# A change to a kernel

A Trainium2 kernel in raw Bass. Each change is traced through the code before it is run; then its result is given, and at the end why.

## The inputs

From the reference program:

~~~python
kernel_name = 'mk_decoder_preln_d1_seqx_r4_9d57a5'
~~~

The reference program's inputs, by name, type and shape:

~~~text
x: float32 [8, 256, 1024]
ctx_4096: float32 [8, 256, 1024]
L0_attn_Win: float32 [128, 1024]
L0_attn_bin: float32 [128]
L0_attn_ln1_w: float32 [4, 128]
L0_attn_ln1_b: float32 [4, 128]
L0_attn_phz_re: float32 [4, 128]
L0_attn_phz_im: float32 [4, 128]
L0_attn_lc_re: float32 [4, 128]
L0_attn_lc_im: float32 [4, 128]
L0_attn_sc_lin: float32 [4, 128]
L0_attn_ln2_w: float32 [4, 128]
L0_attn_ln2_b: float32 [4, 128]
L0_attn_W1: float32 [4, 512, 128]
L0_attn_b1: float32 [4, 512]
L0_attn_W2: float32 [4, 128, 512]
L0_attn_b2: float32 [4, 128]
L0_attn_lnl_w: float32 [128]
L0_attn_lnl_b: float32 [128]
L0_attn_Wout: float32 [1024, 128]
L0_attn_bout: float32 [1024]
L0_xattn_conv_w: float32 [1, 2, 7]
L0_xattn_bn_gamma: float32 [1]
L0_xattn_bn_beta: float32 [1]
L0_ffn_gate_w: float32 [1024, 8]
L0_ffn_expert_w: float32 [8, 1024, 1024]
~~~

## The kernel

This version passes the check below. Parts that the changes do not touch are left out, as marked.

~~~python
from contextlib import ExitStack
import concourse.bass as bass
from concourse import mybir
F32 = mybir.dt.float32
I32 = mybir.dt.int32
U32 = mybir.dt.uint32
BF16 = mybir.dt.bfloat16
ALU = mybir.AluOpType
ACT = mybir.ActivationFunctionType
AX = mybir.AxisListType
ds = bass.ds
P = 128
# ... lines 13 to 19 left out
def decoder_kernel(nc, x, ctx_map, w_in, b_in, ln1_w, ln1_b, phz_re, phz_im, lc_re, lc_im, sc_lin, ln2_w, ln2_b,
                   w1, b1, w2, b2, lnl_w, lnl_b, w_out, b_out, conv_w, bn_gamma, bn_beta, gate_w, expert_w, out):
    B, S, D = x.shape
    DM = w_in.shape[0]
    NL = ln1_w.shape[0]
    FF = w1.shape[1]
    E = gate_w.shape[1]
    N = B * S
    NT = N // P
    KD = D // P
    FT = FF // P
    CW = BANK
    CH = N // CW
# ... lines 33 to 51 left out
    with ctx:
# ... lines 53 to 65 left out
        bank = [ctx.enter_context(nc.psum_tensor(f"bank{i}", [P, BANK], F32)) for i in range(8)]
        ident = sb("ident", [P, P])
        ones = sb("ones", [P, P])
# ... lines 69 to 94 left out
        w1raw = in_t(FF).rearrange("p (t m) -> p t m", t=FT)
# ... lines 96 to 175 left out
        def products(pe, t):
            for n in range(2):
# ... lines 178 to 184 left out
                nc.tensor.matmul(to, ident[:, :], X[:, t, cols], start=False, stop=True).then_inc(o2_mm, 1)
# ... lines 186 to 189 left out
        VISITS = NL * CH
        FINAL = VISITS + CH
# ... lines 192 to 223 left out
        e_stat, e_mean, e_ve, e_rt, e_bc, e_bcs, e_h = (sem(n) for n in ("e_stat", "e_mean", "e_ve", "e_rt", "e_bc", "e_bcs", "e_h"))
# ... lines 225 to 231 left out
        w2c = [in_sel(FT, P) for _ in range(2)]
        cs = [in_sel(P) for _ in range(2)]
        b1f = [in_sel(FT) for _ in range(2)]
# ... lines 235 to 249 left out
        hid = Xf[:, 0:2 * FT * CW].rearrange("p (q t n) -> p q t n", q=2, t=FT)
# ... lines 251 to 253 left out
        BC1, BC2, ZB, OB, HD, SMALL, TURN = 0, 1, 2, 3, (4, 5), 6, 7
# ... lines 255 to 259 left out
        act1, a_turn, b_turn, scanned, a_back, b_back, z_mm, h_mid = (sem(n) for n in ("act1", "a_turn", "b_turn", "scanned", "a_back", "b_back", "z_mm", "h_mid"))
        hid_mm, hid_act, o_mm, h_out = (sem(n) for n in ("hid_mm", "hid_act", "o_mm", "h_out"))
        def chunk(buf, v):
            return buf[:, (v % CH) * CW:(v % CH + 1) * CW]
        def by_seq(buf, v):
            return chunk(buf, v).rearrange("p (b s) -> p b s", b=BPC)
        def par(v, k):
            return layer_par[:, v // CH, k:k + 1]
# ... lines 268 to 281 left out
        def prepared(s):
            p, step = divmod(s + 3, CH)
            return [(0, 0), (0, 1), (0, 2)] if s == -2 else [(p, step)] if 0 < p < NL and step < 3 else []
        with nc.Block() as block:
            @block.sync
            def _(sp):
# ... lines 288 to 320 left out
                sp.dma_start(bout_b, b_out.rearrange("(a d) -> a d", a=1).to_broadcast([P, D])).then_inc(ld_bout, 16)
# ... lines 322 to 328 left out
                sp.dma_start(convw[:, :], conv_w.rearrange("a c j -> a (c j)").to_broadcast([P, 2 * TAPS])).then_inc(ld_misc, 16)
                sp.dma_start(bn_gb[:, 0:1], bn_gamma.rearrange("(a d) -> a d", a=1).to_broadcast([P, 1])).then_inc(ld_misc, 16)
                sp.dma_start(bn_gb[:, 1:2], bn_beta.rearrange("(a d) -> a d", a=1).to_broadcast([P, 1])).then_inc(ld_misc, 16)
# ... lines 332 to 342 left out
                sp.wait_ge(o_mm, VISITS)
# ... lines 344 to 346 left out
            def _(pool):
# ... lines 348 to 355 left out
                def doubled(m):
                    cb = c_m.unsqueeze(2).to_broadcast([P, NL, m])
                    sb_ = s_m.unsqueeze(2).to_broadcast([P, NL, m])
# ... lines 359 to 379 left out
                def power(v, ve_done, done):
                    pool.wait_ge(ve_done, v + 1)
                    g.tensor_tensor(rs[:, v % CH, :], ve[:, v % CH, :], neg_half[:, 0:TPC], ALU.pow).then_inc(done, 1)
                def turn_in(v):
                    hold(pool, act1, v + 1)
                    g.tensor_tensor(by_seq(b_buf, v), by_seq(yn, v), sin_t[:, v // CH:v // CH + 1, :].to_broadcast([P, BPC, S]), ALU.mult).then_inc(b_turn, 1)
                def turn_out(v):
                    hold(pool, scanned, v + 1)
                    g.tensor_tensor(by_seq(b_buf, v), by_seq(b_buf, v), sin_t[:, v // CH:v // CH + 1, :].to_broadcast([P, BPC, S]), ALU.mult).then_inc(b_back, 1)
# ... lines 389 to 433 left out
                g.memset(ident[:, :], 0.0).then_inc(const_ready, 1)
                g.memset(ones[:, :], 1.0).then_inc(const_ready, 1)
# ... lines 436 to 441 left out
                g.affine_select(out=ident[:, :], in_=ident[:, :], compare_op=ALU.not_equal, fill=1.0, base=0,
# ... lines 443 to 448 left out
                g.iota(io_slot, [[1, SLOTS]], base=0, channel_multiplier=0).then_inc(const_ready, 1)
                g.iota(io_rev, [[0, NT], [-1, E]], base=E, channel_multiplier=0).then_inc(const_ready, 1)
                g.iota(io_step, [[0, E], [P, NT]], base=0, channel_multiplier=0).then_inc(const_ready, 1)
                g.iota(io_tok, [[P, NT]], base=1, channel_multiplier=1).then_inc(const_ready, 1)
                g.iota(io_spare, [[0, 1]], base=N + 1, channel_multiplier=1).then_inc(const_ready, 1)
                g.iota(io_part, [[0, 1]], base=0, channel_multiplier=1).then_inc(const_ready, 1)
                g.memset(cos_t[:, :, 0:1], 1.0)
                g.memset(sin_t[:, :, 0:1], 0.0).then_inc(tab_pool, 1)
                pool.wait_ge(set_dve, 17)
                g.tensor_tensor(tmp[:, 8, :], tmp[:, 6, :], pos_half[:, 0:NL], ALU.pow).then_inc(set_pool, 1)
                g.tensor_tensor(tmp[:, 9, :], tmp[:, 6, :], neg_half[:, 0:NL], ALU.pow).then_inc(set_pool, 1)
                for dst, val in ((c_low, LOW), (c_width, HIGH - LOW), (c_one, 1.0), (c_aim, AIM_S), (c_inv, -1.0)):
                    ins = g.memset(dst, val)
                ins.then_inc(sel_pool, 1)
                pool.wait_ge(set_dve, 20)
                for s in range(FIRST, SLOTS_END):
                    if 0 <= s + 4 < CH:
                        power_x(s + 4)
                    if s < -1:
                        for m in range(*((0, 4), (4, 7), (7, 8))[s + 4]):
                            doubled(1 << m)
                    if 0 <= s + 2 < FINAL:
                        power(s + 2, ve1, rt1)
                    if s > 0 and starts(s, 4) is not None:
                        third_threshold(starts(s, 4))
                    if starts(s, 5) is not None:
                        other_end(starts(s, 5))
                        last_threshold(starts(s, 5))
                    if 0 <= s + 1 < VISITS:
                        turn_out(s + 1)
                    if 0 <= s < VISITS:
                        power(s, ve2, rt2)
                    if 0 <= s + 2 < VISITS:
                        turn_in(s + 2)
                    if s == 0:
                        third_threshold(0)
                    if starts(s, 2) is not None:
                        first_thresholds(starts(s, 2))
            @block.tensor
            def _(pe):
                in_turn = [[]]
                def turn_free():
                    for done, n in in_turn[0]:
                        pe.wait_ge(done, n)
                def variance(v, first, done):
                    for i in range(TPC):
                        mm = nc.tensor.matmul(var_at(v, first)[:, i:i + 1], chunk(sq, v)[:, i * P:(i + 1) * P], inv_col[:, :], start=True, stop=True)
                    mm.then_inc(done, 1)
                def spread(v, to, done):
                    for i in range(TPC):
                        mm = nc.tensor.matmul(bank[to][:, i * P:(i + 1) * P], rs[:, v % CH, i:i + 1].to_broadcast([P, P]), ident[:, :], start=True, stop=True)
                    mm.then_inc(done, 1)
                def var_first(v):
                    pe.wait_ge(sq1, v + 1)
                    if v >= 1:
                        pe.wait_ge(ve1, v)
                    if 3 <= v < VISITS + 3:
                        pe.wait_ge(ve2, v - 2)
                    if v >= 1:
                        pe.wait_ge(b1_set, min(max(v - 2, 0) // CH, NL - 1) + 1)
                    variance(v, True, var1)
                def spread_first(v):
                    pe.wait_ge(rt1, v + 1)
                    if v >= 1:
                        pe.wait_ge(yn1, v)
                    else:
                        pe.wait_ge(wo_set, 4)
                    spread(v, BC1, bc1)
                def var_second(v):
                    pe.wait_ge(sq2, v + 1)
                    pe.wait_ge(ve1, v + 3)
                    variance(v, False, var2)
                def spread_second(v):
                    pe.wait_ge(rt2, v + 1)
                    if v >= 1:
                        pe.wait_ge(yn2, v)
                    spread(v, BC2, bc2)
                def z(v):
                    pe.wait_ge(cs_set, v // CH + 1)
                    pe.wait_ge(a_back, v + 1)
                    pe.wait_ge(b_back, v + 1)
                    if v >= 1:
                        pe.wait_ge(h_mid, v)
                    nc.tensor.matmul(bank[ZB][:, :], cs[v // CH % 2], chunk(a_buf, v), start=True, stop=False)
                    nc.tensor.matmul(bank[ZB][:, :], cs[v // CH % 2], chunk(b_buf, v), start=False, stop=True).then_inc(z_mm, 1)
                def hidden(v):
                    pe.wait_ge(w1_s, v // CH + 1)
                    pe.wait_ge(yn2, v + 1)
                    for t in range(FT):
                        if v * FT + t >= 2:
                            pe.wait_ge(hid_act, v * FT + t - 1)
                        nc.tensor.matmul(bank[HD[t % 2]][:, :], w1s[v // CH % 2][:, t * P:(t + 1) * P], chunk(yn, v), start=True, stop=True).then_inc(hid_mm, 1)
                def back(v, first, last):
                    if first == 0:
                        pe.wait_ge(w2_set, v // CH + 1)
                        if v >= 1:
                            pe.wait_ge(h_out, v)
                        pe.wait_ge(h_mid, v + 1)
                        nc.tensor.matmul(bank[OB][:, :], ident[:, :], chunk(H, v), start=True, stop=False)
                    for t in range(first, last):
                        pe.wait_ge(hid_act, v * FT + t + 1)
                        mm = nc.tensor.matmul(bank[OB][:, :], w2c[v // CH % 2][:, t, :], hid[:, v % 2, t, :], start=False, stop=(t == FT - 1))
                    if last == FT:
                        mm.then_inc(o_mm, 1)
                def fill(b, n):
                    if n == 0:
                        for h in range(CT):
                            pe.wait_ge(ctx_in[b % 2][h], (b // 2) * 16 + 16)
                    turn_free()
                    for k in (2 * n, 2 * n + 1):
                        for h in range(CT):
                            mm = nc.tensor.transpose(bank[TURN][:, (k % 2) * S + h * P:(k % 2) * S + (h + 1) * P],
                                                     cin(b, h)[:, k * P:(k + 1) * P], ident[:, :])
                    mm.then_inc(ctx_tp, 1)
                    in_turn[0] = [(ctx_set, 4 * b + n + 1)]
                def prepare(p, step):
                    if step == 0:
                        pe.wait_ge(w1_in, p * 16 + 16)
                        turn_free()
                        for t in range(FT):
                            mm = nc.tensor.transpose(bank[TURN][:, t * P:(t + 1) * P], w1raw[:, t, :], ident[:, :])
                        mm.then_inc(w1_tp, 1)
                        in_turn[0] = [(w1_u, p + 1), (w1_s, p + 1)]
                    if step == 1:
                        pe.wait_ge(w2_in, p * 16 + 16)
                        turn_free()
                        for t in range(FT):
                            mm = nc.tensor.matmul(bank[TURN][:, t * P:(t + 1) * P], w2raw[:, t * P:(t + 1) * P], center[:, :], start=True, stop=True)
                        mm.then_inc(w2_tp, 1)
                        in_turn[0] = [(w2_set, p + 1)]
                    if step == 2:
                        pe.wait_ge(w1_u, p + 1)
                        pe.wait_ge(ve1 if p == 0 else ve2, max(CH * p, 1))
# ... lines 582 to 587 stand in the diff
                        if t >= 1:
                            pe.wait_ge(emb_tpev, 2 * t + h - 1)
                        for j in range(4):
                            k = 4 * h + j
                            mm = nc.tensor.transpose(bank[HD[h]][:, j * P:(j + 1) * P], x_row(t)[:, k * P:(k + 1) * P], ident[:, :])
                        mm.then_inc(emb_tp, 1)
                def embedded(t):
                    q, u = divmod(t, TPC)
                    if u == 0 and q > 0:
                        pe.wait_ge(e_h, q)
                    pe.wait_ge(emb_tpev, 2 * t + 2)
                    for k in range(KD):
                        mm = nc.tensor.matmul(bank[OB][:, u * P:(u + 1) * P], win_t[:, k, :], x_t[t % 2][:, k, :], start=(k == 0), stop=(k == KD - 1))
                    mm.then_inc(emb_mm, 1)
                def embed(q):
                    for u in range(TPC):
                        t = q * TPC + u
                        if t + 1 < NT:
                            x_turned(t + 1)
                        embedded(t)
                    pe.wait_ge(e_rt, q + 1)
                    if q > 0:
                        pe.wait_ge(e_bcs, q)
                    spread(q, ZB, e_bc)
                pe.wait_ge(const_ready, 10)
                pe.wait_ge(ld_rows, 14 * 16)
                nc.tensor.transpose(bank[0][:, 0:59], rows_raw[0:59, :], ident[0:59, 0:59]).then_inc(set_pe, 1)
                pe.wait_ge(set_dve, 4)
                nc.tensor.matmul(bank[1][:, 0:NL], center[:, :], layer_par[:, :, B2], start=True, stop=True)
                nc.tensor.matmul(bank[1][:, NL:NL + 1], center[:, :], block_par[:, 0:1], start=True, stop=True).then_inc(set_pe, 1)
                pe.wait_ge(win_cent, 4)
                for t in range(KD):
                    mm = nc.tensor.matmul(bank[2 + t // 4][:, (t % 4) * P:(t % 4 + 1) * P], nat[:, 0, t * P:(t + 1) * P], center[:, :], start=True, stop=True)
                mm.then_inc(set_pe, 1)
                x_turned(0)
                pe.wait_ge(set_act, 2)
                for s in range(FIRST, SLOTS_END):
                    b0, h0 = batch_at(s, 0)
                    if 0 <= s + 4 < CH:
                        embed(s + 4)
                    if s == -4:
                        pe.wait_ge(ld_wout, 16)
                        pe.wait_ge(set_dve, 30)
                        for t in range(KD):
                            mm = nc.tensor.transpose(bank[t // 4][:, (t % 4) * P:(t % 4 + 1) * P], wo_raw[:, t * P:(t + 1) * P], ident[:, :])
                        mm.then_inc(wo_tp, 1)
                    if s == -3:
                        pe.wait_ge(wo_set, 2)
                        for n in range(2):
                            mm = nc.tensor.matmul(bank[n][:, :], block_par[:, 2:3].to_broadcast([P, P]), wo_t[:, n * BANK:(n + 1) * BANK], start=True, stop=True)
                        mm.then_inc(bo_mm, 1)
                    if 0 <= s - 1 < VISITS:
                        hidden(s - 1)
                    if 0 <= s + 2 < FINAL:
                        spread_first(s + 2)
                    if 0 <= s - 1 < VISITS:
                        back(s - 1, 0, 2)
                    if 0 <= s < VISITS:
                        var_second(s)
                    if 0 <= s - 1 < VISITS:
# ... lines 648 to 667 stand in the diff
                    products(pe, t)
                pe.wait_ge(off_set, 4)
                turn_free()
                nc.tensor.matmul(bank[TURN][:, 0:1], ones[:, :], off_any[:, 0:1], start=True, stop=True).then_inc(off_mm, 1)
            @block.scalar
            def _(act):
                a = nc.scalar
                def square(v, done):
                    a.activation(chunk(sq, v), chunk(H, v), ACT.Square).then_inc(done, 1)
                def last(v):
                    act.wait_ge(o_mm, v + 1)
                    a.activation(chunk(sq, v), bank[OB][:, :], ACT.Square, bias=par(v, B2)).then_inc(sq1, 1)
                    a.activation(chunk(H, v), bank[OB][:, :], ACT.Identity, bias=par(v, B2)).then_inc(h_out, 1)
                def silu(v):
                    act.wait_ge(yn1, v + 1)
                    a.activation(chunk(yn, v), chunk(yn, v), ACT.Silu, scale=par(v, LN1W), bias=par(v, LN1B)).then_inc(act1, 1)
                def hidden(v):
                    act.wait_ge(b1_set, v // CH + 1)
                    for t in range(FT):
                        if v >= 2:
                            act.wait_ge(o_mm, v - 1)
                        act.wait_ge(hid_mm, v * FT + t + 1)
                        a.activation(hid[:, v % 2, t, :], bank[HD[t % 2]][:, :], ACT.Silu, bias=b1f[v // CH % 2][:, t:t + 1]).then_inc(hid_act, 1)
                def copies(b, n):
                    if b >= KEPT:
                        hold(act, masked_out, (b - KEPT) * KD + 2 * n + 2)
                    act.wait_ge(ctx_tp, 4 * b + n + 1)
                    a.activation(tile_y(b, slice(2 * n, 2 * n + 2)), bank[TURN][:, :].rearrange("p (k s) -> p k s", k=2), ACT.Copy,
                                 scale=-1.0).then_inc(ctx_set, 1)
                def count(b, at, sums, done, first, last):
                    for i in range(first, last):
                        out_ = unread[:, i, :] if b == 0 and done is not s2_sum else signs(b, i)
                        a.activation(out_, tile_y(b, i), ACT.Sign, bias=at[b % 2][:, i:i + 1], accum_out=sums[b % 2][:, i:i + 1]).then_inc(done, 1)
                def count_low(b, first, last):
                    hold(act, t0_set, b + 1)
                    count(b, t_lo, s_lo, s0_sum, first, last)
                def count_high(b, first, last):
                    hold(act, s0_sum, b * (2 * KD) + KD + first)
                    count(b, t_hi, s_hi, s0_sum, first, last)
                def count_third(b, first, last):
                    hold(act, t1_set, b + 1)
                    hold(act, s0_sum, b * (2 * KD) + 2 * KD)
                    count(b, t_1, s_1, s1_sum, first, last)
                def count_last(b, first, last):
                    hold(act, t2_set, b + 1)
                    hold(act, s1_sum, b * KD + KD)
                    if b >= 2:
                        hold(act, picked, 4 * (b - 1))
                    count(b, t_2, s_2, s2_sum, first, last)
                def prepare(p, step):
                    if step == 0:
                        act.wait_ge(w1_s, p + 1)
                        if p > 0:
                            hold(act, b1_mm, p)
                        a.copy(w1u, bank[TURN][:, :]).then_inc(w1_u, 1)
                    if step == 1:
                        if p >= 2:
                            hold(act, o_mm, (p - 1) * CH)
                        act.wait_ge(w2_tp, p + 1)
                        a.copy(w2c[p % 2].rearrange("p t m -> p (t m)"), bank[TURN][:, :]).then_inc(w2_set, 1)
                def x_copies(q):
                    for t in range(q * TPC, (q + 1) * TPC):
                        for h in range(2):
                            if t >= 2:
                                act.wait_ge(emb_mm, t - 1)
                            act.wait_ge(emb_tp, 2 * t + h + 1)
                            a.copy(x_t[t % 2][:, 4 * h:4 * h + 4, :], bank[HD[h]][:, :].rearrange("p (k n) -> p k n", k=4)).then_inc(emb_tpev, 1)
                    act.wait_ge(e_bc, q + 1)
                    a.copy(chunk(sq, q), bank[ZB][:, :]).then_inc(e_bcs, 1)
                act.wait_ge(set_pe, 3)
                for n in range(2):
                    a.copy(win_t[:, 4 * n:4 * n + 4, :].rearrange("p k m -> p (k m)"), bank[2 + n][:, :]).then_inc(set_act, 1)
                act.wait_ge(set_dve, 18)
                a.activation(layer_par[:, :, RHO], tmp[:, 10, :], ACT.Tanh).then_inc(set_act, 1)
                for s in range(FIRST, SLOTS_END):
                    b0, h0 = batch_at(s, 0)
                    if 0 <= s + 4 < CH:
                        x_copies(s + 4)
                    if s == -4:
                        act.wait_ge(wo_tp, 1)
# ... lines 748 to 770 left out
                    if 0 <= s - 1 < VISITS:
                        hidden(s - 1)
                    if 0 <= s < VISITS:
# ... lines 774 to 786 left out
                    if 0 <= s + 2 < VISITS:
# ... lines 788 to 794 left out
                    if 0 <= s - 1 < VISITS:
# ... lines 796 to 801 left out
            def _(dve):
                v_ = nc.vector
                def turn_in(v):
                    hold(dve, act1, v + 1)
                    v_.tensor_tensor(by_seq(a_buf, v), by_seq(yn, v), cos_t[:, v // CH:v // CH + 1, :].to_broadcast([P, BPC, S]), ALU.mult).then_inc(a_turn, 1)
                def scan(v):
# ... lines 808 to 811 left out
                    rho = par(v, RHO).to_broadcast([P, S])
# ... lines 813 to 817 left out
                def turn_out(v):
                    hold(dve, scanned, v + 1)
                    v_.tensor_tensor(by_seq(a_buf, v), by_seq(a_buf, v), cos_t[:, v // CH:v // CH + 1, :].to_broadcast([P, BPC, S]), ALU.mult).then_inc(a_back, 1)
                def middle(v):
                    dve.wait_ge(z_mm, v + 1)
                    v_.tensor_tensor(chunk(H, v), chunk(H, v), bank[ZB][:, :], ALU.add).then_inc(h_mid, 1)
                def plus_eps(v, first, var_done, done):
                    dve.wait_ge(var_done, v + 1)
                    v_.tensor_scalar(ve[:, v % CH, :], var_at(v, first), EPS, None, ALU.add).then_inc(done, 1)
                def scale(v, src, bc_done, done):
                    if v >= CH:
                        hold(dve, h_out, v - CH + 1)
# ... lines 830 to 862 left out
                def pick(b):
# ... lines 864 to 869 left out
                    v_.tensor_tensor(chosen, iota_lane[:, 0:WINDOW].unsqueeze(1).to_broadcast([P, KD, WINDOW]),
                                     rank[e].unsqueeze(2).to_broadcast([P, KD, WINDOW]), ALU.is_equal).then_inc(picked, 1)
# ... lines 872 to 901 left out
                def prepare(p, step):
                    if step == 0:
                        if p >= 2:
                            dve.wait_ge(hid_mm, (p - 1) * CH * FT)
                        dve.wait_ge(w1_tp, p + 1)
                        v_.tensor_scalar(w1s[p % 2], bank[TURN][:, :], layer_par[:, p, LN2W:LN2W + 1], None, ALU.mult).then_inc(w1_s, 1)
                        if p >= 2:
                            dve.wait_ge(z_mm, (p - 1) * CH)
                        v_.tensor_scalar(cs[p % 2], center[:, :], layer_par[:, p, SCL:SCL + 1], None, ALU.mult).then_inc(cs_set, 1)
                    if step == 2:
                        if p >= 2:
                            dve.wait_ge(hid_act, (p - 1) * CH * FT)
                        dve.wait_ge(b1_mm, p + 1)
                        v_.tensor_tensor(b1f[p % 2], bank[SMALL][:, 32:32 + FT], layer_par[:, p, B1:B1 + FT], ALU.add).then_inc(b1_set, 1)
# ... lines 916 to 928 left out
                    hold(dve, e_mean, q * TPC + TPC)
                    v_.tensor_scalar(ve[:, q, :], mv[:, :, 1], EPS, None, ALU.add).then_inc(e_ve, 1)
                def embedded(q):
                    dve.wait_ge(emb_mm, q * TPC + TPC)
                    dve.wait_ge(e_bcs, q + 1)
                    v_.tensor_tensor(chunk(H, q), bank[OB][:, :], chunk(sq, q), ALU.mult).then_inc(e_h, 1)
                    hold(dve, e_h, q + 1)
                    v_.tensor_scalar(chunk(H, q), chunk(H, q), block_par[:, 0:1], None, ALU.add).then_inc(emb_ev, 1)
                n_band = [0]
                def banded(ins):
                    n_band[0] += 1
                    ins.then_inc(tab_dve, 1)
                    dve.wait_ge(tab_dve, n_band[0])
                def taps(c):
                    if c == 0:
                        dve.wait_ge(ld_misc, NMISC * 16)
                    banded(v_.tensor_scalar(band[:, c, :], ewide[:, 0:3 * P], convw[:, c * TAPS:c * TAPS + 1], None, ALU.mult))
                    for j in range(1, TAPS):
                        w_ = convw[:, c * TAPS + j:c * TAPS + j + 1]
                        banded(v_.scalar_tensor_tensor(band[:, c, :], ewide[:, j:j + 3 * P], w_, band[:, c, :], ALU.mult, ALU.add))
                dve.wait_ge(const_ready, 17)
                link(v_.tensor_scalar(center[:, :], ident[:, :], -1.0 / P, None, ALU.add))
                dve.wait_ge(set_pe, 1)
                link(v_.tensor_copy(layer_par[:, :, 0:6], bank[0][:, 0:24].rearrange("p (k l) -> p l k", k=6)))
                link(v_.tensor_copy(layer_par[:, :, B1:B1 + FT], bank[0][:, 40:56].rearrange("p (l t) -> p l t", l=NL)))
                link(v_.tensor_copy(block_par[:, 0:3], bank[0][:, 56:59]))
                link(v_.tensor_copy(ph[:, :, :], bank[0][:, 24:40].rearrange("p (k l) -> p k l", k=4)))
                dve.wait_ge(ld_win, 16)
                v_.bn_stats(st6[:, 0, 0:6], nat[:, 0, 0:BANK]).then_inc(win_cent, 1)
                v_.bn_stats(st6[:, 0, 6:12], nat[:, 0, BANK:D]).then_inc(win_cent, 1)
                dve.wait_ge(win_cent, 2)
                v_.bn_aggr(mv[:, 0, :], st6[:, 0, :]).then_inc(win_cent, 1)
                dve.wait_ge(win_cent, 3)
                v_.tensor_scalar(nat[:, 0, :], nat[:, 0, :], mv[:, 0, 0:1], None, ALU.subtract).then_inc(win_cent, 1)
                re, im, lr, li = (ph[:, k, :] for k in range(4))
                t_re, t_im, t_max, t_inv, t_a, t_b, t_q, t_z, t_sq, t_rsq, t_r, c_m, s_m, t_c, t_s = (tmp[:, k, :] for k in range(15))
                link(v_.scalar_tensor_tensor(t_re, re, -1.0, re, ALU.mult, ALU.max))
                link(v_.scalar_tensor_tensor(t_im, im, -1.0, im, ALU.mult, ALU.max))
                link(v_.tensor_tensor(t_max, t_re, t_im, ALU.max))
                link(v_.tensor_scalar(t_inv, t_max, 1e-37, None, ALU.max))
                link(v_.reciprocal(t_inv, t_inv))
                link(v_.tensor_tensor(t_a, re, t_inv, ALU.mult))
                link(v_.tensor_tensor(t_b, im, t_inv, ALU.mult))
                link(v_.tensor_scalar(t_z, t_max, 0.0, None, ALU.is_equal))
                link(v_.tensor_tensor(t_a, t_a, t_z, ALU.add))
                link(v_.tensor_tensor(t_c, t_a, t_a, ALU.mult))
                link(v_.tensor_tensor(t_s, t_b, t_b, ALU.mult))
                link(v_.tensor_tensor(t_q, t_c, t_s, ALU.add))
                dve.wait_ge(set_pool, 2)
                link(v_.tensor_tensor(t_r, t_max, t_sq, ALU.mult))
                assert n_link[0] == 18
                link(v_.tensor_tensor(c_m, t_a, t_rsq, ALU.mult))
                link(v_.tensor_tensor(s_m, t_b, t_rsq, ALU.mult))
                x_stats(0)
                link(v_.tensor_tensor(t_re, lr, t_a, ALU.mult))
                link(v_.tensor_tensor(t_im, li, t_b, ALU.mult))
                link(v_.tensor_tensor(t_re, t_re, t_im, ALU.subtract))
                link(v_.tensor_tensor(layer_par[:, :, UR0], t_re, t_rsq, ALU.mult))
                link(v_.tensor_tensor(t_re, lr, t_b, ALU.mult))
                link(v_.tensor_tensor(t_im, li, t_a, ALU.mult))
                link(v_.tensor_tensor(t_re, t_re, t_im, ALU.add))
                link(v_.scalar_tensor_tensor(layer_par[:, :, UI0], t_re, -1.0, t_rsq, ALU.mult, ALU.mult))
                dve.wait_ge(set_pe, 2)
                link(v_.tensor_copy(layer_par[:, :, B2], bank[1][:, 0:NL]))
                link(v_.tensor_copy(block_par[:, 0:1], bank[1][:, NL:NL + 1]))
                assert n_link[0] == 30
                link(v_.tensor_copy(iota_lane[:, :], io_lane))
                link(v_.tensor_copy(iota_slot[:, :], io_slot))
                link(v_.tensor_copy(rev_e[:, :, :], io_rev))
                link(v_.tensor_copy(step_t[:, :, :], io_step))
                link(v_.tensor_copy(tok1[:, :], io_tok))
                link(v_.tensor_copy(spare[:, :], io_spare))
                link(v_.tensor_scalar(io_part, io_part, 5, None, ALU.logical_shift_right))
                link(v_.tensor_copy(quarter[:, :], io_part))
                link(v_.tensor_scalar(later_t[:, :], step_t[:, :, :].rearrange("p e t -> p (e t)"), 0.0, None, ALU.is_gt))
                for s in range(FIRST, SLOTS_END):
                    b1, h1 = batch_at(s, 1)
                    b7, h7 = batch_at(s, 7)
                    b9, h9 = batch_at(s, 9)
                    if 0 <= s + 2 < FINAL:
# ... lines 1009 to 1016 stand in the diff
                        if p > 0 and step == 0:
# ... lines 1018 to 1023 stand in the diff
                            means(b1)
                    if 0 <= s + 1 < VISITS:
                        scan(s + 1)
                    if 0 <= s < VISITS:
                        plus_eps(s, False, var2, ve2)
                    if b7 is not None:
                        greatest(b7, h7, 0)
                    if 0 <= s + 2 < FINAL:
                        scale(s + 2, BC1, bc1, yn1)
                    if 0 <= s + 1 < VISITS:
                        turn_out(s + 1)
                    if b9 is not None:
                        mask(b9, h9)
                    if b7 is not None:
                        taken(b7, h7)
                    if b7 is not None:
                        greatest(b7, h7, 1)
                        if h7 == 1:
                            pick(b7)
                    if 0 <= s + 4 < CH:
                        embedded(s + 4)
                    if s == -4:
                        dve.wait_ge(wo_ev, 2)
                        for n in range(2):
                            v_.tensor_scalar(wout_t[:, n * BANK:(n + 1) * BANK], bank[n][:, :], block_par[:, 1:2], None, ALU.mult).then_inc(wo_set, 1)
                    if s == -3:
                        dve.wait_ge(bo_mm, 1)
                        dve.wait_ge(ld_bout, 16)
                        for n in range(2):
                            v_.tensor_tensor(bout_b[:, n * BANK:(n + 1) * BANK], bank[n][:, :], bout_b[:, n * BANK:(n + 1) * BANK], ALU.add).then_inc(wo_set, 1)
                    for p, step in prepared(s):
                        if p == 0 or step == 2:
                            prepare(p, step)
                    if 0 <= s < VISITS:
                        scale(s, BC2, bc2, yn2)
                    if s in (0, 1):
                        taps(s)
                    if s == 2:
                        split_bias()
                hold(dve, masked_out, B * KD)
                v_.tensor_scalar(off, m_cnt, -float(KC), None, ALU.add).then_inc(off_set, 1)
                hold(dve, off_set, 1)
                v_.tensor_tensor(off, off, off, ALU.mult).then_inc(off_set, 1)
                hold(dve, off_set, 2)
                v_.tensor_reduce(off_one, off, AX.X, ALU.max).then_inc(off_set, 1)
                hold(dve, off_set, 3)
                v_.tensor_scalar(off_any, off_one, 0.25, None, ALU.is_gt).then_inc(off_set, 1)
                hold(dve, off_mm, 1)
                v_.tensor_copy(off_i[:, :], bank[TURN][:, 0:1]).then_inc(off_set, 1)
        free = TPC * D
        cin_all = Xf[:, free:free + CT * D].rearrange("p (h l) -> p h l", h=CT)
        WA = S + PADS
        w_all = Xf[:, free + CT * D:free + CT * D + KD * WA].rearrange("p (i s) -> p i s", i=KD)
        assert free + CT * D + KD * WA <= 3 * free
        top_all = Xf[:, 3 * free:3 * free + KD * 8].rearrange("p (i s) -> p i s", i=KD)
        all_in, all_tp, all_w, all_max, all_rep, all_mask = (sem(n) for n in ("all_in", "all_tp", "all_w", "all_max", "all_rep", "all_mask"))
        with nc.Block() as block:
            @block.sync
            def _(sp):
                missed = sp.value_load(off_i[0:1, 0:1], min_val=0, max_val=P)
                with sp.If(missed > 0):
                    sp.sem_inc(all_tp, 1)
                    with sp.Fori(0, B) as b:
                        sp.wait_ge(all_tp, b + 1)
                        sp.dma_start(cin_all, ctx_map[ds(b, 1), :, :].rearrange("a (h p) l -> p (a h) l", p=P)).then_inc(all_in, 16)
            @block.tensor
            def _(pe):
                missed = pe.value_load(off_i[0:1, 0:1], min_val=0, max_val=P)
                with pe.If(missed > 0):
                    with pe.Fori(0, B) as b:
                        pe.wait_ge(all_in, b * 16 + 16)
                        pe.wait_ge(all_w, b * 5 + 1)
                        for k in range(KD):
                            for h in range(CT):
                                mm = nc.tensor.transpose(bank[k // 2][:, (k % 2) * S + h * P:(k % 2) * S + (h + 1) * P],
                                                         cin_all[:, h, k * P:(k + 1) * P], ident[:, :])
                        mm.then_inc(all_tp, 1)
            @block.vector
            def _(dve):
                v = nc.vector
# ... lines 1104 to 1245 left out
        def weighted(k, j):
            return nc.vector.tensor_tensor(of_prob[k][:, :, j, 0:SLOTS], at_slot[k][:, :, 0:SLOTS], piece[j][:, k, :].unsqueeze(2).to_broadcast([P, NT, SLOTS]), ALU.mult)
# ... lines 1248 to 1275 left out
        with nc.Block() as block:
# ... lines 1277 to 1311 left out
            def _(pe):
                def turned(t):
                    b, u = divmod(t, CT)
                    pe.wait_ge(ln_out, t + 1)
                    for j in range(KU):
                        if b > 0 and u == 0:
                            pe.wait_ge(t_set, (b - 1) * KD + 2 * j + 2)
                        for k in (2 * j, 2 * j + 1):
                            at = (k % 2) * S + u * P
                            mm = nc.tensor.transpose(bank[TB[j]][:, at:at + P], ring[u][:, k * P:(k + 1) * P], ident[:, :])
# ... lines 1322 to 1345 left out
                nc.tensor.matmul(bank[1][:, 0:2], ones[:, :], gsum[:, :], start=True, stop=True).then_inc(g_pe, 1)
                pe.wait_ge(g_dve, 6)
                nc.tensor.matmul(bank[6][:, 0:2], ones[:, :], gsum[:, :], start=True, stop=True).then_inc(g_pe, 1)
                first_part(pe, 2, KU, KD)
                first_part(pe, 3, 0, KU)
                def back(b):
                    for n in range(2):
                        wait_gated(pe, b, n)
                        for h in range(CT):
                            if b > 0:
                                pe.wait_ge(x2_done, 4 * (b - 1) + 2 * n + h + 1)
                            for j in range(KU):
                                mm = nc.tensor.transpose(bank[BACK[2 * h + n]][:, j * P:(j + 1) * P], T[:, n * KU + j, b * S + h * P:b * S + (h + 1) * P], ident[:, :])
                            mm.then_inc(back_mm, 1)
                def first_turned(c):
                    pe.wait_ge(p1_cp, c + 1)
                    for u in range(GROUP // P):
                        t = c * (GROUP // P) + u
                        mm = nc.tensor.transpose(bank[P1_BANK][:, t * E:(t + 1) * E], by_expert[c % 2][:, u * P:(u + 1) * P], ident[0:E, 0:E])
# ... lines 1365 to 1377 left out
                nc.tensor.matmul(bank[P1_BANK][:, NT * E:NT * E + E], ones[:, :], g_part, start=True, stop=True).then_inc(gs_mm, 1)
# ... lines 1379 to 1391 left out
                nc.tensor.matmul(bank[TOTAL][:, 0:E], ones[:, :], prefix[:, :, NT - 1], start=True, stop=True).then_inc(r_pe, 1)
                nc.tensor.matmul(bank[PLACE][:, 0:NT * E], upto_neg[:, :], flat(either), start=True, stop=False)
                nc.tensor.matmul(bank[PLACE][:, 0:NT * E], ones[:, :], flat(prefix), start=False, stop=True).then_inc(r_pe, 1)
# ... lines 1395 to 1407 left out
            def _(act):
# ... lines 1409 to 1462 left out
                for k in range(QK):
                    a.copy(sel[:, k, :].rearrange("p (i b) -> p i b", i=QK), ident[:, k * QP:(k + 1) * QP].unsqueeze(1).to_broadcast([P, QK, QP])).then_inc(r_sel, 1)
                a.copy(lane_row, iota_lane[:, :]).then_inc(r_sel, 1)
                a.activation(tile_base, step_t[:, 0, :].unsqueeze(2).to_broadcast([P, NT, WIDE]), ACT.Copy, scale=float(QK)).then_inc(r_sel, 1)
# ... lines 1467 to 1471 left out
            def _(dve):
# ... lines 1473 to 1524 left out
                link(v.tensor_tensor(z[:, :, :], z[:, :, :], gmean[:, :].unsqueeze(2).to_broadcast([P, 2, KD * B]), ALU.subtract))
# ... lines 1526 to 1530 left out
                link(v.tensor_tensor(z[:, :, :], z[:, :, :], grs[:, :].unsqueeze(2).to_broadcast([P, 2, KD * B]), ALU.mult))
# ... lines 1532 to 1542 left out
                def over_e(ap):
                    return ap.unsqueeze(2).to_broadcast([P, NT, E])
                def over_t(ap):
                    return ap.unsqueeze(1).to_broadcast([P, NT, E])
# ... lines 1547 to 1616 left out
                route(v.tensor_tensor(full[:, :, :], step_t[:, :, :], bank[TOTAL][:, 0:E].unsqueeze(2).to_broadcast([P, E, NT]), ALU.is_lt))
                route(v.tensor_reduce(need[:, :], full[:, :, :], AX.X, ALU.add))
                route(v.tensor_tensor_scan(end, ones[:, 0:E], need[:, :], 0.0, ALU.mult, ALU.add))
                dve.wait_ge(r_pe, 2)
                route(v.scalar_tensor_tensor(place[:, :, :], begin.unsqueeze(1).to_broadcast([P, NT, E]), float(P),
                                             bank[PLACE][:, 0:NT * E].rearrange("p (e t) -> p t e", e=E), ALU.mult, ALU.add))
                route(v.tensor_tensor(hot[:, :, :, :], hot[:, :, :, :], place[:, :, :].unsqueeze(1).to_broadcast([P, 2, NT, E]), ALU.mult))
# ... lines 1624 to 1629 left out
                for k in range(2):
                    route(v.tensor_tensor(at_slot[k][:, :, 0:SLOTS], iota_slot[:, :].unsqueeze(1).to_broadcast([P, NT, SLOTS]),
                                          slot_i[:, k, :].unsqueeze(2).to_broadcast([P, NT, SLOTS]), ALU.is_equal))
# ... lines 1633 to 1668 left out
        with nc.Block() as block:
# ... lines 1670 to 1763 left out
            def _(dve):
# ... lines 1765 to 1786 left out
                weigh(dve, v.tensor_tensor(past[:, :, :], iota_slot[:, :].unsqueeze(1).to_broadcast([P, E, SLOTS]),
                                      end.unsqueeze(2).to_broadcast([P, E, SLOTS]), ALU.is_ge))
# ... lines 1789 to 1859 left out
~~~

## The check

Each version is built for the chip and then run in the instruction-level simulator with its race detector on. The run must end, and the outputs must be finite and agree with the reference within bounds. A version can fail by a data race, a semaphore race, a deadlock, NaN or inf, wrong values, a read of memory that it has not written, or a refusal by the build. The simulator fills memory that was never written with NaN and refuses most reads of bytes that still belong to an earlier tile.

## Change 1, to the kernel above

~~~diff
--- before.py
+++ after.py
@@ -582,6 +582,12 @@
                         for t in range(FT):
                             mm = nc.tensor.matmul(bank[SMALL][:, 32 + t:33 + t], w1u[:, t * P:(t + 1) * P], layer_par[:, p, LN2B:LN2B + 1], start=True, stop=True)
                         mm.then_inc(b1_mm, 1)
+                dense = ones[:, :].bitcast(BF16).unsqueeze(1).to_broadcast([P, 2, 2 * P])
+                def keep_busy(s, n):
+                    if 0 <= s - 1 < VISITS:
+                        pe.wait_ge(hid_act, s * FT)
+                        for i in range(n):
+                            nc.tensor.matmul(bank[HD[0]][:, :].rearrange("p (a n) -> p a n", a=2), ident[:, :].bitcast(BF16)[:, 0:P], dense, start=(i == 0), stop=(i == n - 1))
                 def x_turned(t):
                     pe.wait_ge(x_in[t % RING], (t // RING) * 16 + 16)
                     for h in range(2):
@@ -648,20 +654,23 @@
                         back(s - 1, 2, FT)
                     if b0 is not None:
                         fill(b0, 2 * h0)
+                    keep_busy(s, 2)
                     for p, step in prepared(s):
                         if p > 0 and step == 2:
                             prepare(p, step)
                     if 0 <= s < VISITS:
                         spread_second(s)
+                    if 0 <= s + 1 < VISITS:
+                        z(s + 1)
+                    keep_busy(s, 3)
                     if b0 is not None:
                         fill(b0, 2 * h0 + 1)
                     for p, step in prepared(s):
                         if p == 0 or step < 2:
                             prepare(p, step)
+                    keep_busy(s, 2)
                     if 0 <= s + 3 < FINAL:
                         var_first(s + 3)
-                    if 0 <= s + 1 < VISITS:
-                        z(s + 1)
                 pe.wait_ge(yn1, FINAL)
                 pe.wait_ge(b_split, 12)
                 for t in range(EARLY):
@@ -1009,8 +1018,6 @@
                         plus_eps(s + 2, True, var1, ve1)
                     if 0 <= s + 5 < CH:
                         x_stats(s + 5)
-                    if 0 <= s < VISITS:
-                        middle(s)
                     if 0 <= s + 1 < VISITS:
                         turn_in(s + 1)
                     for p, step in prepared(s - 1):
@@ -1018,6 +1025,8 @@
                             prepare(p, step)
                     if b7 is not None:
                         without_under(b7, h7)
+                    if 0 <= s < VISITS:
+                        middle(s)
                     if b1 is not None:
                         stats(b1, h1)
                         if h1 == 1:
~~~

### Trace

1. Hunks in order.
 - `keep_busy(s, n)` is new: bf16 matmuls of `ident` and `ones` views into `bank[HD[0]]` (bank 4), after a wait on `hid_act`.
 - It is called three times per slot on PE, and `z(s + 1)` moves from after `var_first(s + 3)` to just after `spread_second(s)`. This touches bank 3 (`ZB`), `z_mm` and `cs_set`.
 - DVE's `middle(s)` moves from before `turn_in(s + 1)` to after `without_under`. This touches `H`, bank 3 and `h_mid`.

2. Sizes. Four `w1` tiles fill a bank, so FT=4, and `bank[0][:, 40:56]` gives NL=4. `var_first(s+3)` needs `sq1` at s+4, and `last(s-1)` supplies count CH+s when each visit adds one. This fits CH=4, so VISITS=16 and embedding runs in slots -4 to -1.

3. Dummy operands. `ones` as BF16 is [P,256], broadcast to [P,2,256], so 512 columns. The weight view is [P,128], and the output is bank 4 viewed as [P,2,256] fp32, exactly 2 KiB. The words 0x3F800000 and 0 split into the bf16 values 0 and 1, all finite. PE waited for `const_ready` 10 before the loop, after both fills. The operands are legal and written.

4. Does a dummy overwrite live bank 4 data? At s=1 the wait is `hid_act` 4, at s=8 it is 32 and at s=16 it is 64: every activation of visit s-1. `back(s-1, 2, FT)` already waits for the same value, so no new blocking appears. The next `hidden` restarts the bank with `start=True`, and PE matmuls complete in order. `x_turned` last uses bank 4 in slot -1. Closed by `pe.wait_ge(hid_act, s * FT)`.

5. Can the moved `middle(s)` deadlock? It waits for `z_mm` s+1, issued by PE in slot s-1. The printed calls it now follows are `turn_in(s+1)`, needing `act1` s+2; a step-0 prepare, whose `w1_tp` came a slot earlier; and `without_under`, whose body is left out. `scan` does not use bank 3, and `plus_eps(s, False, ...)` still follows `middle`. No cycle shows.

6. Can the earlier z deadlock? `z(s+1)` needs `a_back` and `b_back` s+2 and `h_mid` s+1. DVE's `turn_out(s+1)` needs `bc1` s+3, already issued by `spread_first(s+2)`. From slot 0 on, Pool's `turn_out(s+1)` precedes `power(s, ve2, rt2)`, for which `spread_second(s)` already waits. For z(4) at s=3, `cs_set` 2 comes from DVE in slot 2. For z(0), `cs_set` 1 comes in slot -2. Nothing waits backwards.

7. Is bank 3 free for z in steady state? For v≥1, `pe.wait_ge(h_mid, v)` covers the previous DVE read. For v=0 that wait is absent, so the preceding user matters. In slot -1 `embed(3)` ends with `spread(q, ZB, e_bc)`, and ACT then runs `act.wait_ge(e_bc, q + 1)` and `a.copy(chunk(sq, q), bank[ZB][:, :])`, raising `e_bcs` to 4. What makes z(0) follow that read?

8. PE waits between that spread and the new z(0), slot -1:
 - `embed(3)` itself waited only for `e_bcs` 3, and `emb_tpev` 32 precedes the ACT copy.
 - `spread_first(1)` waits for `rt1` 2, fed by `var_first(1)` of slot -2, and for `yn1` 1, from DVE's `scale(0)` in slot -2.
 - The first `fill`'s `turn_free` waits for `w2_set` 1, from the slot -2 prepare.
 - `keep_busy(-1, 2)` and `spread_second(-1)` are guarded off.
 - z(0) waits for `cs_set` 1, `a_back` 1 and `b_back` 1. DVE reaches `turn_out(0)` through `act1` 1, scan and `scale(1)`, before `embedded(3)`, the DVE call that waits for `e_bcs` 4. Pool reaches its own through `scanned` 1.

9. The old order had two later guards before z(0). The second fill's `turn_free` waited for `ctx_set` of the first fill in slot -1, an ACT copy queued after `x_copies(3)`. `var_first(2)` waited for `sq1` 3, whose ACT slot is left out. Both now come after z(0). ACT is FIFO, so the fill guard did order the ZB copy if a batch fills in this slot; nothing printed replaces it. Parts of `scan` and `scale` are left out and could hold a wait, but no printed line does.

10. Consequence: ACT's read of bank 3 and PE's `start=True` write are unordered, on the same bank and all quadrants. The Trainium skill's PSUM page requires semaphore ordering by bank and quadrant, since TensorE writes against ScalarE reads collide. The copy may usually finish first while DVE scans, yet likely timing is no order.

11. Weighing. The dummies, shapes and waits close, and no deadlock shows. The one open place is z(0) against the last embedding copy out of `ZB`, a one-time race at slot -1. The forecast is a data race on bank 3, tempered by the unseen lines.

Verdict before the run: it fails with a data race (chance of passing: 35 in 100).

### Result

The version failed with a data race.

~~~text
PsumBankConflict: PSUM bank conflict (core 0): PE WRITE(bank2) and the earlier Activation READ(bank2) both use PSUM bank 2, partitions 0-31, and nothing orders them: the earlier instruction is Activation instruction #53 and engine PE is only synchronized with Activation instructions through #52.
Prior Instruction I-2951 : ACT TensorCopy wait:S[e_bc]>=4 out=[dt.float32@nat_set+3584:[[4096, 128], [1, 512]]] in=[dt.float32@bank2_set:[[512, 128], [1, 512]]]  update:S[e_bcs]++1
Current Instruction I-1541 :  PE Matmult wait:S[b_back]>=1 out=[dt.float32@bank2_set:[[512, 128], [1, 512]]] in=[dt.float32@X_set+4096:[[16384, 128], [1, 512]], dt.float32@T_set+6144:[[16384, 128], [1, 128]]] start_tensor_calc=True stop_tensor_calc=False tile_size=(128, 128) tile_position=(0, 0) 
~~~

## Trying a fix

Steps 7 to 10 found it: the copy waiting for `e_bc` 4 reads `bank[ZB]`, and z(0)'s first matmul waits only for `b_back` 1. The message's bank2 is right, since `ZB` is 2, not 3. z(0) needs the copy's own count, `e_bcs` at `CH`.

~~~diff
--- before.py
+++ after.py
@@ -530,4 +530,6 @@
                     if v >= 1:
                         pe.wait_ge(h_mid, v)
+                    else:
+                        pe.wait_ge(e_bcs, CH)
                     nc.tensor.matmul(bank[ZB][:, :], cs[v // CH % 2], chunk(a_buf, v), start=True, stop=False)
                     nc.tensor.matmul(bank[ZB][:, :], cs[v // CH % 2], chunk(b_buf, v), start=False, stop=True).then_inc(z_mm, 1)
~~~

The four `x_copies` calls raise `e_bcs` to 4, so the wait places the last read of `bank[ZB]` before z(0). ACT makes that copy at the head of slot -1 and needs only PE work already issued there, so no cycle arises. Later visits keep `h_mid`. The remaining risk is a second conflict, in left-out lines or after the final dummies, that this stop hid; the printed waits show none. Chance of passing: 88 in 100.

The patched version passed the check.

The run confirms that the added wait orders z(0) after the copy and that no second fault stops the check; the patched version was not run on a chip. It cures the fault and keeps all of change 1. It gives up one overlap, z(0) beside the last embedding copy. "z(0)'s first matmul waits only for `b_back` 1" is too narrow: z(0) also waits for `cs_set` 1 and `a_back` 1, neither of which covers the copy.

## Why change 1 failed

The Trainium skill's PSUM page gives the rule: a TensorE write that overlaps a ScalarE read in one bank and quadrant raises `PSUM_COLLISION` and mostly gives wrong reads. The change moved z(0) ahead of two waits on ACT work that it used to follow: `turn_free` in the second `fill`, if a batch fills there, and `sq1` 3 in `var_first(2)`. Which one gave the order cannot be told from the printed code. On a chip: not run.

The trace in hindsight. The forecast was right. Steps 7 to 9 decided it: the missing `h_mid` wait at v=0, the list of PE waits in slot -1, and the two guards now behind `z(0)`. The number of the bank is false. Step 1 says "bank 3 (`ZB`)", and steps 5, 7, 10 and 11 repeat bank 3; in the tuple `ZB` is 2 and `OB` is 3. The argument went by the name `ZB`, so it stands. Step 5's claim that `scan` avoids the bank, and step 3's that both fills precede `const_ready` 10, rest on left-out lines. So does step 9's placing of the `ctx_set` copy after `x_copies(3)`, since the ACT calls of `copies` are not printed. The failing run does settle that no unseen wait orders this pair, and the patched version passed with one wait added in `z`.

To carry over. When an access to a shared PSUM bank moves earlier, list the waits it now precedes, and check the first trip separately, where `if v >= 1` skips the steady-state wait and the bank's last user is the setup phase.
